# Row-max loads of both attention layers move from the sync engine's queue to the scalar engine's queue, behind the copy that fills their source

A Trainium2 kernel in raw Bass, reviewed for correctness before it was run.

## The reference

~~~python
import numpy as np
import jax
import jax.numpy as jnp
def _softmax(x, axis=-1):
    return jax.nn.softmax(x, axis=axis)
def _gelu(x):
    return jax.nn.gelu(x, approximate=True)
def _silu(x):
    return jax.nn.silu(x)
def _sigmoid(x):
    return jax.nn.sigmoid(x)
def _layernorm(x, axis=-1, eps=1e-05):
    m = jnp.mean(x, axis=axis, keepdims=True)
    v = jnp.var(x, axis=axis, keepdims=True)
    return (x - m) / jnp.sqrt(v + eps)
def _scatter_add(tgt, idx, src, axis=0):
    return tgt.at[idx].add(src)
def _segment_sum(src, seg, n):
    return jax.ops.segment_sum(src, seg, n)
kernel_name = 'mk_xattn_ffn_d2_seqx_r8_52f7ee'
def setup_inputs(seed: int=0):
    np.random.seed(seed)
    _w = jnp.asarray
    def _rec_inputs():
        import jax
        import jax.numpy as jnp
        _rk = jax.random.key(seed)
        x = -0.0002928 + 1 * jax.random.normal(jax.random.fold_in(_rk, 1), (8, 256, 128), jnp.float32)
        _lenS = 256 - jax.random.randint(jax.random.fold_in(_rk, 7), (8,), 0, max(1, 256 // 4) + 1, jnp.int32)
        _lenS2 = 256 - jax.random.randint(jax.random.fold_in(_rk, 8), (8,), 0, max(1, 256 // 4) + 1, jnp.int32)
        _ctx_1024P = jax.random.normal(jax.random.fold_in(_rk, 11), (8, 16, 128), jnp.float32)
        _ctx_1024c = jax.random.dirichlet(jax.random.fold_in(_rk, 511), 0.3 * jnp.ones((16,), jnp.float32), (8, 256))
        _ctx_1024t = jnp.einsum('bsk,bkd->bsd', _ctx_1024c, _ctx_1024P)
        _ctx_1024t = _ctx_1024t * jax.lax.rsqrt(jnp.mean(jnp.square(_ctx_1024t)) + 1e-12) * 0.953939
        ctx_1024 = -1.39393e-06 + 0.999914 * (_ctx_1024t + 0.3 * jax.random.normal(jax.random.fold_in(_rk, 611), (8, 256, 128), jnp.float32))
        _validS = jnp.arange(256)[None, :] < _lenS[:, None]
        _validS2 = jnp.arange(256)[None, :] < _lenS2[:, None]
        _causal = jnp.tril(jnp.ones((256, 256), dtype=bool))
        mask_Bx1xSxS2_ik1 = jnp.where(jnp.broadcast_to(_validS2[:, None, None, :], (8, 1, 256, 256)), 1, 0).astype(jnp.int32)
        return (x, ctx_1024, mask_Bx1xSxS2_ik1)
    x, ctx_1024, mask_Bx1xSxS2_ik1 = _rec_inputs()
    def _L0_xattn_setup():
        import jax, jax.numpy as jnp
        import numpy as np
        D_MODEL = 128
        HEADS = 16
        HEAD_DIM = D_MODEL // HEADS
        key = jax.random.key(seed)
        ks = jax.random.split(key, 11)
        B, S = (2, 256)
        scale = 1.0 / np.sqrt(D_MODEL)
        inp = {'Q': jax.random.normal(ks[0], (B, S, D_MODEL), jnp.float32), 'K': jax.random.normal(ks[1], (B, S, D_MODEL), jnp.float32), 'V': jax.random.normal(ks[2], (B, S, D_MODEL), jnp.float32), 'Wq': jax.random.normal(ks[3], (D_MODEL, D_MODEL), jnp.float32) * scale, 'bq': jnp.zeros((D_MODEL,), jnp.float32), 'Wk': jax.random.normal(ks[4], (D_MODEL, D_MODEL), jnp.float32) * scale, 'bk': jnp.zeros((D_MODEL,), jnp.float32), 'Wv': jax.random.normal(ks[5], (D_MODEL, D_MODEL), jnp.float32) * scale, 'bv': jnp.zeros((D_MODEL,), jnp.float32), 'Wo': jax.random.normal(ks[6], (D_MODEL, D_MODEL), jnp.float32) * scale, 'bo': jnp.zeros((D_MODEL,), jnp.float32)}
        return inp
    _L0_xattn_all = _L0_xattn_setup()
    _L0_xattn_in = {k: v for k, v in _L0_xattn_all.items() if k in ('Wq', 'bq', 'Wk', 'bk', 'Wv', 'bv', 'Wo', 'bo')}
    del _L0_xattn_all
    def _L0_ffn_setup():
        import jax, jax.numpy as jnp
        import numpy as np
        B, S, D_MODEL, D_HIDDEN = (4, 256, 128, 512)
        def act_quant(x):
            scale = 127.0 / jnp.clip(jnp.max(jnp.abs(x), axis=-1, keepdims=True), 1e-05)
            return jnp.clip(jnp.round(x * scale), -128, 127) / scale
        def weight_quant(w):
            scale = 1.0 / jnp.clip(jnp.mean(jnp.abs(w)), 1e-05)
            return jnp.clip(jnp.round(w * scale), -1, 1) / scale
        def bit_linear(x, w):
            xq = x + jax.lax.stop_gradient(act_quant(x) - x)
            wq = w + jax.lax.stop_gradient(weight_quant(w) - w)
            return jnp.einsum('bsd,hd->bsh', xq, wq)
        def depthwise_conv1d(x_bcl, w, b):
            y = jax.lax.conv_general_dilated(x_bcl, w, window_strides=(1,), padding=[(1, 1)], dimension_numbers=('NCH', 'OIH', 'NCH'), feature_group_count=x_bcl.shape[1])
            return y + b[None, :, None]
        key = jax.random.key(seed)
        ks = jax.random.split(key, 5)
        lim1 = 1.0 / np.sqrt(D_MODEL)
        lim2 = 1.0 / np.sqrt(D_HIDDEN)
        limc = 1.0 / np.sqrt(3.0)
        return {'x': jax.random.normal(ks[0], (B, S, D_MODEL), dtype=jnp.float32), 'w1': jax.random.uniform(ks[1], (D_HIDDEN, D_MODEL), jnp.float32, -lim1, lim1), 'conv_w': jax.random.uniform(ks[2], (D_HIDDEN, 1, 3), jnp.float32, -limc, limc), 'conv_b': jax.random.uniform(ks[3], (D_HIDDEN,), jnp.float32, -limc, limc), 'w2': jax.random.uniform(ks[4], (D_MODEL, D_HIDDEN), jnp.float32, -lim2, lim2)}
    _L0_ffn_all = _L0_ffn_setup()
    _L0_ffn_in = {k: v for k, v in _L0_ffn_all.items() if k in ('w1', 'conv_w', 'conv_b', 'w2')}
    del _L0_ffn_all
    def _L1_xattn_setup():
        import jax, jax.numpy as jnp
        import numpy as np
        NUM_HEADS = 16
        D_MODEL = 128
        DEPTH = D_MODEL // NUM_HEADS
        def _split_heads(x):
            B, S, _ = x.shape
            return x.reshape(B, S, NUM_HEADS, DEPTH).transpose(0, 2, 1, 3)
        key = jax.random.key(seed)
        ks = jax.random.split(key, 12)
        B, S = (4, 256)
        q = jax.random.normal(ks[0], (B, S, D_MODEL), dtype=jnp.float32)
        k = jax.random.normal(ks[1], (B, S, D_MODEL), dtype=jnp.float32)
        v = jax.random.normal(ks[2], (B, S, D_MODEL), dtype=jnp.float32)
        mask = jax.random.randint(ks[3], (B, 1, S, S), 0, 2, dtype=jnp.int32)
        sc = 1.0 / np.sqrt(D_MODEL)
        Wq = jax.random.normal(ks[4], (D_MODEL, D_MODEL), dtype=jnp.float32) * sc
        Wk = jax.random.normal(ks[5], (D_MODEL, D_MODEL), dtype=jnp.float32) * sc
        Wv = jax.random.normal(ks[6], (D_MODEL, D_MODEL), dtype=jnp.float32) * sc
        Wo = jax.random.normal(ks[7], (D_MODEL, D_MODEL), dtype=jnp.float32) * sc
        bq = jnp.zeros((D_MODEL,), jnp.float32)
        bk = jnp.zeros((D_MODEL,), jnp.float32)
        bv = jnp.zeros((D_MODEL,), jnp.float32)
        bo = jnp.zeros((D_MODEL,), jnp.float32)
        return {'query': q, 'key': k, 'value': v, 'mask': mask, 'Wq': Wq, 'bq': bq, 'Wk': Wk, 'bk': bk, 'Wv': Wv, 'bv': bv, 'Wo': Wo, 'bo': bo}
    _L1_xattn_all = _L1_xattn_setup()
    _L1_xattn_in = {k: v for k, v in _L1_xattn_all.items() if k in ('Wq', 'bq', 'Wk', 'bk', 'Wv', 'bv', 'Wo', 'bo')}
    del _L1_xattn_all
    def _L1_ffn_setup():
        import jax, jax.numpy as jnp
        import numpy as np
        H = 128
        EH = 512
        E = 8
        TOP_K = 2
        EPS = 1e-09
        key = jax.random.key(seed)
        k1, k2, k3, k4 = jax.random.split(key, 4)
        s_h = 1.0 / np.sqrt(H)
        s_eh = 1.0 / np.sqrt(EH)
        return {'hidden_states': jax.random.normal(k1, (4, 256, H), dtype=jnp.float32), 'router_w': jax.random.uniform(k2, (E, H), jnp.float32, -s_h, s_h), 'fc1_w': jax.random.uniform(k3, (E, EH, H), jnp.float32, -s_h, s_h), 'fc2_w': jax.random.uniform(k4, (E, H, EH), jnp.float32, -s_eh, s_eh)}
    _L1_ffn_all = _L1_ffn_setup()
    _L1_ffn_in = {k: v for k, v in _L1_ffn_all.items() if k in ('router_w', 'fc1_w', 'fc2_w')}
    del _L1_ffn_all
    return {'x': x, 'ctx_1024': ctx_1024, 'mask_Bx1xSxS2_ik1': mask_Bx1xSxS2_ik1, 'L0_xattn_Wq': _L0_xattn_in['Wq'], 'L0_xattn_bq': _L0_xattn_in['bq'], 'L0_xattn_Wk': _L0_xattn_in['Wk'], 'L0_xattn_bk': _L0_xattn_in['bk'], 'L0_xattn_Wv': _L0_xattn_in['Wv'], 'L0_xattn_bv': _L0_xattn_in['bv'], 'L0_xattn_Wo': _L0_xattn_in['Wo'], 'L0_xattn_bo': _L0_xattn_in['bo'], 'L0_ffn_w1': _L0_ffn_in['w1'], 'L0_ffn_conv_w': _L0_ffn_in['conv_w'], 'L0_ffn_conv_b': _L0_ffn_in['conv_b'], 'L0_ffn_w2': _L0_ffn_in['w2'], 'L1_xattn_Wq': _L1_xattn_in['Wq'], 'L1_xattn_bq': _L1_xattn_in['bq'], 'L1_xattn_Wk': _L1_xattn_in['Wk'], 'L1_xattn_bk': _L1_xattn_in['bk'], 'L1_xattn_Wv': _L1_xattn_in['Wv'], 'L1_xattn_bv': _L1_xattn_in['bv'], 'L1_xattn_Wo': _L1_xattn_in['Wo'], 'L1_xattn_bo': _L1_xattn_in['bo'], 'L1_ffn_router_w': _L1_ffn_in['router_w'], 'L1_ffn_fc1_w': _L1_ffn_in['fc1_w'], 'L1_ffn_fc2_w': _L1_ffn_in['fc2_w']}
def reference(x, ctx_1024, mask_Bx1xSxS2_ik1, L0_xattn_Wq, L0_xattn_bq, L0_xattn_Wk, L0_xattn_bk, L0_xattn_Wv, L0_xattn_bv, L0_xattn_Wo, L0_xattn_bo, L0_ffn_w1, L0_ffn_conv_w, L0_ffn_conv_b, L0_ffn_w2, L1_xattn_Wq, L1_xattn_bq, L1_xattn_Wk, L1_xattn_bk, L1_xattn_Wv, L1_xattn_bv, L1_xattn_Wo, L1_xattn_bo, L1_ffn_router_w, L1_ffn_fc1_w, L1_ffn_fc2_w):
    import jax
    import jax.numpy as jnp
    def _L0_xattn_ref(Q, K, V, Wq, bq, Wk, bk, Wv, bv, Wo, bo):
        import jax, jax.numpy as jnp
        import numpy as np
        D_MODEL = 128
        HEADS = 16
        HEAD_DIM = D_MODEL // HEADS
        B, S, _ = Q.shape
        def proj(x, W, b):
            y = x @ W.T + b
            return y.reshape(B, S, HEADS, HEAD_DIM).transpose(0, 2, 1, 3)
        q = proj(Q, Wq, bq)
        k = proj(K, Wk, bk)
        v = proj(V, Wv, bv)
        scores = jnp.einsum('bhqd,bhkd->bhqk', q, k) / jnp.sqrt(jnp.asarray(HEAD_DIM, q.dtype))
        weights = jax.nn.softmax(scores, axis=-1)
        ctx = jnp.einsum('bhqk,bhkd->bhqd', weights, v)
        concat = ctx.transpose(0, 2, 1, 3).reshape(B, S, D_MODEL)
        return concat @ Wo.T + bo
    def _L0_ffn_ref(x, w1, conv_w, conv_b, w2):
        import jax, jax.numpy as jnp
        import numpy as np
        B, S, D_MODEL, D_HIDDEN = (4, 256, 128, 512)
        def act_quant(x):
            scale = 127.0 / jnp.clip(jnp.max(jnp.abs(x), axis=-1, keepdims=True), 1e-05)
            return jnp.clip(jnp.round(x * scale), -128, 127) / scale
        def weight_quant(w):
            scale = 1.0 / jnp.clip(jnp.mean(jnp.abs(w)), 1e-05)
            return jnp.clip(jnp.round(w * scale), -1, 1) / scale
        def bit_linear(x, w):
            xq = x + jax.lax.stop_gradient(act_quant(x) - x)
            wq = w + jax.lax.stop_gradient(weight_quant(w) - w)
            return jnp.einsum('bsd,hd->bsh', xq, wq)
        def depthwise_conv1d(x_bcl, w, b):
            y = jax.lax.conv_general_dilated(x_bcl, w, window_strides=(1,), padding=[(1, 1)], dimension_numbers=('NCH', 'OIH', 'NCH'), feature_group_count=x_bcl.shape[1])
            return y + b[None, :, None]
        h = bit_linear(x, w1)
        h = depthwise_conv1d(h.transpose(0, 2, 1), conv_w, conv_b)
        h = h.transpose(0, 2, 1)
        h = jax.nn.silu(h)
        return bit_linear(h, w2)
    def _L1_xattn_ref(query, key, value, mask, Wq, bq, Wk, bk, Wv, bv, Wo, bo):
        import jax, jax.numpy as jnp
        import numpy as np
        NUM_HEADS = 16
        D_MODEL = 128
        DEPTH = D_MODEL // NUM_HEADS
        def _split_heads(x):
            B, S, _ = x.shape
            return x.reshape(B, S, NUM_HEADS, DEPTH).transpose(0, 2, 1, 3)
        B, Sq, _ = query.shape
        q = _split_heads(query @ Wq + bq)
        k = _split_heads(key @ Wk + bk)
        v = _split_heads(value @ Wv + bv)
        scale = 1.0 / jnp.sqrt(jnp.asarray(DEPTH, q.dtype))
        logits = jnp.einsum('bhqd,bhkd->bhqk', q, k) * scale
        logits = logits + mask.astype(logits.dtype) * -1000000000.0
        attn = jax.nn.softmax(logits, axis=-1)
        out = jnp.einsum('bhqk,bhkd->bhqd', attn, v)
        out = out.transpose(0, 2, 1, 3).reshape(B, Sq, D_MODEL)
        return out @ Wo + bo
    def _L1_ffn_ref(hidden_states, router_w, fc1_w, fc2_w):
        import jax, jax.numpy as jnp
        import numpy as np
        H = 128
        EH = 512
        E = 8
        TOP_K = 2
        EPS = 1e-09
        orig_shape = hidden_states.shape
        flat = hidden_states.reshape(-1, H)
        gate_logits = flat @ router_w.T
        gate_probs = jax.nn.softmax(gate_logits, axis=-1)
        topk_w, topk_idx = jax.lax.top_k(gate_probs, TOP_K)
        topk_w = topk_w / jnp.maximum(topk_w.sum(-1, keepdims=True), EPS)
        w_te = jnp.einsum('tke,tk->te', jax.nn.one_hot(topk_idx, E, dtype=topk_w.dtype), topk_w)
        out = jnp.zeros_like(flat)
        for e in range(E):
            h = jax.nn.silu(flat @ fc1_w[e].T)
            y = h @ fc2_w[e].T
            out = out + w_te[:, e:e + 1] * y
        return out.reshape(orig_shape)
    x = x + _L0_xattn_ref(_layernorm(x, axis=-1), ctx_1024, ctx_1024, L0_xattn_Wq, L0_xattn_bq, L0_xattn_Wk, L0_xattn_bk, L0_xattn_Wv, L0_xattn_bv, L0_xattn_Wo, L0_xattn_bo)
    x = x + _L0_ffn_ref(_layernorm(x, axis=-1), L0_ffn_w1, L0_ffn_conv_w, L0_ffn_conv_b, L0_ffn_w2)
    x = x + _L1_xattn_ref(_layernorm(x, axis=-1), ctx_1024, ctx_1024, mask_Bx1xSxS2_ik1, L1_xattn_Wq, L1_xattn_bq, L1_xattn_Wk, L1_xattn_bk, L1_xattn_Wv, L1_xattn_bv, L1_xattn_Wo, L1_xattn_bo)
    x = x + _L1_ffn_ref(_layernorm(x, axis=-1), L1_ffn_router_w, L1_ffn_fc1_w, L1_ffn_fc2_w)
    return x
_drawn_inputs = setup_inputs
def setup_inputs(seed=0):
    import zlib
    import numpy as np
    out = dict(_drawn_inputs(seed))
    spreads = {'L0_xattn_bq': (0.0, 0.372),
     'L0_xattn_bk': (0.0, 0.8),
     'L0_xattn_bv': (0.0, 0.1),
     'L0_xattn_bo': (0.0, 0.1),
     'L1_xattn_bq': (0.0, 0.294),
     'L1_xattn_bk': (0.0, 0.8),
     'L1_xattn_bv': (0.0, 0.1),
     'L1_xattn_bo': (0.0, 0.1)}
    factors = {}
    for name, (base, spread) in spreads.items():
        noise = np.random.default_rng([zlib.crc32(name.encode()), seed]).standard_normal(out[name].shape)
        drawn = base * np.exp(spread * noise) if base else spread * noise
        out[name] = jnp.asarray(drawn.astype(out[name].dtype))
    for name, factor in factors.items():
        out[name] = (out[name] * factor).astype(out[name].dtype)
    return out
~~~

## The kernel before

This version passed the check below.

Parts that the change does not touch are left out, as marked.

~~~python
import numpy as np
import concourse.bass as bass
from concourse import mybir
from contextlib import ExitStack
F32 = mybir.dt.float32
F32R = mybir.dt.float32r
BF16 = mybir.dt.bfloat16
I32 = mybir.dt.int32
U32 = mybir.dt.uint32
ALU = mybir.AluOpType
ACT = mybir.ActivationFunctionType
AX = mybir.AxisListType
P = 128
DMA = 16
LN_EPS = 1e-5
QUANT_EPS = 1e-5
ROUND = 1.5 * 2.0 ** 23
MASK_A, MASK_B = 625.0 * 512.0, 3125.0
assert MASK_A * MASK_B == 1e9
STEPS = {
    "pv": (5, 5),
    "router": (None, 1),
# ... lines 23 to 49 left out
AT = [{stage: steps[layer] for stage, steps in STEPS.items()} for layer in range(2)]
def build(nc, inp, out):
    NB, S, D = inp["x"].shape
    NT = S // P
    H = 16
    DH = D // H
    SETS, HPS = 4, 4
    HR = P // HPS
    FF = inp["L0_ffn_w1"].shape[0]
    FC = FF // P
    E, EH, _ = inp["L1_ffn_fc1_w"].shape
    EC = EH // P
    GT = 4
    NTT = NB * NT
    NG = NTT // GT
    NTOK = NTT * P
    EARLY_B = NB - 3
    PACK, PACKS = 4, 4
    RING = PACK * PACKS
    EARLY = (EARLY_B * S * 2 // P - (E - 1)) // PACK * PACK
    TILES = NTOK * 2 // P + E - 1
    LATE = TILES - EARLY
    ROW = D + 2
    WR = 3
    SLOTS = ((E - 1) * NTT + TILES + RING - 1) // RING * RING * P
    QSCALE = float(1.0 / np.sqrt(np.float32(DH)))
    assert D == P and DH * H == D and SETS * HPS == H
    with ExitStack() as ctx:
        def sb(name, shape, dt=F32):
            return ctx.enter_context(nc.sbuf_tensor(name, shape, dt))
        def sem(name):
            return ctx.enter_context(nc.semaphore(name))
        ps = ctx.enter_context(nc.psum_tensor("ps", [P, 8, 512], F32))
        BANKS_S = (0, 1)
        BANKS_T = (2, 3, 4)
        BANK_O = (5, 6)
        BANK_M = 7
        BANK_W = (0, 1)
        BANK_X = (2, 3, 4)
        BANKS_E = ((2, 3), (5, 6))
        BANK_XT = 2
        BANK_Y = (3, 4)
# ... lines 92 to 121 left out
        EW = 2 * EC * P
# ... lines 123 to 126 left out
        DA = DH + 1
# ... lines 128 to 166 left out
        NR = E + TILES
# ... lines 168 to 199 left out
        q_dram = [nc.dram_tensor(f"q_dram{r}", (H, HR, S), F32).ap() for r in range(2)]
        k_dram = [nc.dram_tensor(f"k_dram{r}", (H, 3 * DH, S), F32).ap() for r in range(2)]
        slots_dram = nc.dram_tensor("slots_dram", (SLOTS, ROW), F32).ap()
        y_dram = nc.dram_tensor("y_dram", (2 * NTOK, D), F32).ap()
# ... lines 204 to 325 left out
                last = eng.bn_stats(ln_st[:, i, :], x_tile(b, i))
            last.then_inc(s.st, 1)
            hold(eng, s.st, b * 2 + 1)
            if s is ln_f0 and b > 0:
                eng.wait_ge(s.xn, b)
            for i in range(NT):
                last = eng.bn_aggr(ln_mv[:, i, :], ln_st[:, i, :])
            last.then_inc(s.st, 1)
        def ln_power(eng, s, b):
            hold(eng, s.st, b * 2 + 2)
            eng.tensor_scalar(ln_ve[:, 0:NT], ln_mv[:, 0:NT, 1], LN_EPS, None, ALU.add).then_inc(s.rstd, 1)
            eng.wait_ge(s.rstd, b * 2 + 1)
            eng.tensor_tensor(ln_rstd[:, 0:NT], ln_ve[:, 0:NT], minus_half[:, 0:NT], ALU.pow).then_inc(s.rstd, 1)
        def ln_apply(eng, s, b, add_bias=None):
            eng.wait_ge(s.rstd, b * 2 + 2)
            eng.wait_ge(s.xT, b)
            for i in range(NT):
                last = eng.tensor_scalar(xn[:, i, :], x_tile(b, i), ln_mv[:, i, 0:1], ln_rstd[:, i:i + 1],
                                         ALU.subtract, ALU.mult)
            last.then_inc(s.xn, 1)
            if add_bias is not None:
                eng.wait_ge(s.xn, b + 1)
                eng.tensor_tensor(x_tiles(b), x_tiles(b),
                                  add_bias[:, None, :].to_broadcast([P, NT, D]), ALU.add).then_inc(s.q, 1)
        def quant_factors(eng, s, b):
            eng.wait_ge(s.xn, b + 1)
            eng.tensor_reduce(qa[:, :, 0], xn[:, :, :], AX.X, ALU.max, apply_absolute_value=True).then_inc(s.q, 1)
            eng.wait_ge(s.q, b * 6 + 1)
            eng.tensor_scalar(qa[:, :, 1], qa[:, :, 0], QUANT_EPS, 1.0 / 127.0, ALU.max, ALU.mult).then_inc(s.q, 1)
            eng.wait_ge(s.q, b * 6 + 2)
            eng.reciprocal(qa[:, :, 2], qa[:, :, 1]).then_inc(s.q, 1)
        def quantise_rows(eng, s, b):
            hold(eng, s.q, b * 6 + 3)
            for i in range(NT):
                last = eng.tensor_scalar(xn[:, i, :], xn[:, i, :], qa[:, i, 2:3], ROUND, ALU.mult, ALU.add)
            last.then_inc(s.q, 1)
            hold(eng, s.q, b * 6 + 4)
            eng.tensor_scalar(xn[:, :, :], xn[:, :, :], ROUND + 127.0, ROUND - 128.0, ALU.min, ALU.max).then_inc(s.q, 1)
            hold(eng, s.q, b * 6 + 5)
            for i in range(NT):
                last = eng.tensor_scalar(xn[:, i, :], xn[:, i, :], ROUND, qa[:, i, 1:2], ALU.subtract, ALU.mult)
            last.then_inc(s.q, 1)
        def xn_transposes(eng, s, b, bank, col, ready):
            eng.wait_ge(*ready)
            for i in range(NT):
                last = eng.transpose(ps[:, bank, col + i * P:col + (i + 1) * P], xn[:, i, :], ident[:, :])
            last.then_inc(s.xT, 1)
        def stack_loads(eng, a, b, r, half):
            sets = slice(2 * half, 2 * half + 2)
            q_src = q_dram[r].rearrange("(s j) w q -> (j w) s q", j=HPS)
            eng.dma_start(q_stack[r][:, sets, :].bitcast(F32), q_src[:, sets, :]).then_inc(a.stack[half], DMA)
            for j in range(HPS):
                k_src = k_dram[r].rearrange("(s j) w q -> j w s q", j=HPS)[j]
                eng.dma_start(k_blocks[r][j * HR + DH:(j + 1) * HR, sets, j, :].bitcast(F32),
                              k_src[:, sets, :]).then_inc(a.stack[half], DMA)
        def max_loads(eng, a, b, r, half):
            eng.wait_ge(a.mT_sb, b * 2 + half + 1)
            for part in range(2):
                eng.dma_start(q_stack[r][part:part + (HPS - 1) * HR + 1:HR, 2 * half:2 * half + 2, :].bitcast(F32),
                              maxT[part * HPS:(part + 1) * HPS, half, :, :]).then_inc(a.m_in[half], DMA)
        def context_load(eng, a, b):
            eng.dma_start(ctx_in[:, :, :], inp["ctx_1024"][bass.ds(b, 1)].rearrange("o (i p) d -> p (o i) d", p=P)
                          ).then_inc(a.ctx_in, DMA)
        def mask_load(eng, a, b):
            m_src = inp["mask_Bx1xSxS2_ik1"][bass.ds(b, 1)]
            eng.dma_start(mask_in[:, :, :], m_src.rearrange("o u (i p) k -> p (o u i) k", p=P)).then_inc(a.k_in, DMA)
        def expert_load(eng, e):
            eng.dma_start(fc_raw[e % 4][:, 0, :].rearrange("p (c d) -> p c d", c=EC),
                          inp["L1_ffn_fc1_w"][e].rearrange("(c p) d -> p c d", p=P)).then_inc(fc_loaded[e % 4], DMA)
            eng.dma_start(fc_raw[e % 4][:, 1, :], inp["L1_ffn_fc2_w"][e]).then_inc(fc_loaded[e % 4], DMA)
        def in_packs(s):
            return len([j for j in range(TILES) if j // PACK % PACKS == s])
        def pack_landed(j):
            g = j // PACK
            return landed[g % PACKS], (g // PACKS * PACK + min(PACK, TILES - g * PACK)) * DMA
        def table_values(eng, part, row):
            n = (EARLY, LATE)[part]
            top = ((E - 1) * EW, SLOTS - P)[row]
            _, values = nc.values_load_multi_w_load_instructions(
                t_tab[part][0:1, row, 0:n], engines=[eng.engine], min_val=0, max_val=top,
                skip_runtime_bounds_check_because="sums of counts that add up to two for each token")
            return values
        def attention_sync(eng, l, part, between={}):
            a = att[l]
            def body(b, r):
                if exists(b + 2) and (l == 1 or after(b, -2)):
                    if after(b, -2):
                        eng.wait_ge(a.cT_ps, b + 2)
                    else:
                        eng.wait_ge(att[0].cT_ps, NB)
                    context_load(eng, a, b + 2)
                    if l == 1:
                        if after(b, -2):
                            eng.wait_ge(a.k_q, b + 2)
                        mask_load(eng, a, b + 2)
                if exists(b + 1):
                    if exists(b - 1):
                        eng.wait_ge(a.t_ps, b * 16)
                    stack_loads(eng, a, b + 1, 1 - r, 1)
                if exists(b):
                    max_loads(eng, a, b, r, 1)
                if exists(b + 2):
                    eng.wait_ge(a.qk_lo, b + 3)
                    if after(b, -1):
                        for half in range(2):
                            eng.wait_ge(a.stack[half], (b + 1) * 5 * DMA)
                    elif l == 1:
                        for half in range(2):
                            eng.wait_ge(att[0].stack[half], NB * 5 * DMA)
                    eng.dma_start(q_dram[r][:, DH:HR, :].rearrange("h w q -> h (w q)"),
                                  qk_parts[:, 0:3, :].bitcast(F32).rearrange("p t q -> p (t q)")).then_inc(a.to_dram, DMA)
                    eng.dma_start(k_dram[r][:, :, :].rearrange("h w q -> h (w q)"),
                                  qk_parts[:, 3:6, :].bitcast(F32).rearrange("p t q -> p (t q)")).then_inc(a.to_dram, DMA)
                    hold(eng, a.to_dram, (b + 3) * 2 * DMA)
                    if exists(b):
                        eng.wait_ge(a.t_ps, b * 16 + 8)
                    else:
                        if l == 0:
                            eng.wait_ge(stack_zeroed, r + 1)
                            eng.wait_ge(zero_stored, 2 * DMA)
                        else:
                            eng.wait_ge(att[0].t_ps, NB * 16)
                    stack_loads(eng, a, b + 2, r, 0)
                if exists(b + 1):
                    max_loads(eng, a, b + 1, 1 - r, 0)
            bodies(eng, body, part, between)
        @block.sync
        def _(eng):
            x_src = inp["x"].rearrange("b (i p) d -> p (b i) d", p=P)
            def x_load(half):
                t = slice(half * NB * NT // 2, (half + 1) * NB * NT // 2)
                eng.dma_start(x_res[:, t, :], x_src[:, t, :]).then_inc(x_loaded[half], DMA)
            x_load(0)
            for n, w in enumerate("qkvo"):
                eng.dma_start(w_raw[:, n, :], inp[f"L0_xattn_W{w}"]).then_inc(w_loaded, DMA)
            context_load(eng, att[0], 0)
            x_load(1)
            for l in range(2):
                eng.dma_start(bq[l][:, :], inp[f"L{l}_xattn_bq"].rearrange("(p o) -> p o", o=1)).then_inc(bias_loaded, DMA)
                eng.dma_start(bk[l][:, :], inp[f"L{l}_xattn_bk"].rearrange("(p o) -> p o", o=1)).then_inc(bias_loaded, DMA)
                eng.dma_start(bv[l][:, :], inp[f"L{l}_xattn_bv"].rearrange("(p o) -> p o", o=1)).then_inc(bias_loaded, DMA)
                eng.dma_start(bo[l][:, :], inp[f"L{l}_xattn_bo"].partition_broadcast(P)).then_inc(bias_loaded, DMA)
            eng.wait_ge(const_ready, 2)
            for r in range(2):
                eng.dma_start(q_dram[r][:, 0:DH, :], zeros[:, :]).then_inc(zero_stored, DMA)
            for n, dst in enumerate((w_raw[:, 4, :], wk[1][:, :], wv[1][:, :], wo[1][:, :])):
                eng.dma_start(dst, inp[f"L1_xattn_W{'qkvo'[n]}"]).then_inc(w1_loaded, DMA)
            eng.dma_start(ffn_raw[:, 0, :, :], inp["L0_ffn_w1"].rearrange("(c p) d -> p c d", p=P)).then_inc(ffn_loaded, DMA)
            eng.dma_start(ffn_raw[:, 1, :, :], inp["L0_ffn_w2"].rearrange("d (c p) -> d c p", p=P)).then_inc(ffn_loaded, DMA)
            eng.dma_start(conv_w[:, :, :], inp["L0_ffn_conv_w"].rearrange("(c p) o k -> p (c o) k", p=P)).then_inc(ffn_loaded, DMA)
            eng.dma_start(conv_b[:, :], inp["L0_ffn_conv_b"].rearrange("(c p) -> p c", p=P),
                          allow_slow_non_contiguous=True).then_inc(ffn_loaded, DMA)
            eng.dma_start(router_raw[:, :], inp["L1_ffn_router_w"]).then_inc(ffn_loaded, DMA)
            attention_sync(eng, 0, "main 0")
            eng.wait_ge(consts, 1)
            eng.dma_start(slots_dram.rearrange("(p t r) w -> p t (r w)", p=P, r=RING),
                          x_ring[:, None, :, :].rearrange("p o r w -> p o (r w)").to_broadcast(
                              [P, SLOTS // P // RING, RING * ROW])).then_inc(zero_stored, DMA)
            eng.wait_ge(wT_ps, 6)
            eng.wait_ge(wT_sb, 2)
            for e in range(4):
                expert_load(eng, e)
            attention_sync(eng, 1, "head")
            attention_sync(eng, 1, "main 1")
            def rows_load(j, first):
                g = j // PACK
                if g >= PACKS and j % PACK == 0:
                    eng.wait_ge(y_out[g % PACKS], g // PACKS * PACK * DMA)
                eng.dma_start(x_ring[:, j % RING, :], slots_dram[bass.ds(first, P), :]).then_inc(landed[g % PACKS], DMA)
            a = att[1]
            eng.wait_ge(t_ready, 1)
            firsts = table_values(eng, 0, 1)
            eng.wait_ge(a.scattered, EARLY_B * 2 * NT * DMA)
            for j in range(EARLY):
                rows_load(j, firsts[j])
            eng.wait_ge(t_ready, 2)
            firsts = table_values(eng, 1, 1)
            eng.wait_ge(a.scattered, NB * 2 * NT * DMA)
            for j in range(EARLY, TILES):
                rows_load(j, firsts[j - EARLY])
            for s in range(PACKS):
                eng.wait_ge(y_out[s], in_packs(s) * DMA)
            y_src = y_dram.rearrange("(k p n) d -> p k (n d)", k=2, p=P)
            for g in range(NG):
                eng.dma_start(y_back[:, g, :, :], y_src[:, :, g * GT * D:(g + 1) * GT * D]).then_inc(landed[g], DMA)
            dst = out.rearrange("b (i p) d -> p (b i) d", p=P)
            for g in range(NG):
                eng.wait_ge(y_added, 2 * g + 2)
                eng.dma_start(dst[:, g * GT:(g + 1) * GT, :], x_res[:, g * GT:(g + 1) * GT, :]).then_inc(out_stored, DMA)
            eng.wait_ge(out_stored, NG * DMA)
        def route_members(eng, t, r):
            a = att[1]
            eng.wait_ge(a.r_top, 3 * t + 3)
            eng.tensor_tensor(r_gap[:, :], r_top[:, :, 0], r_top[:, :, 1], ALU.subtract).then_inc(a.r_gap, 1)
            if after(t, 0):
                eng.wait_ge(a.rank_ps, t)
            eng.tensor_tensor(r_member[r][:, :, :], r_pick[:, 0, :, :], r_pick[:, 1, :, :], ALU.add).then_inc(a.r_member, 1)
            eng.tensor_copy(r_before[r][:, 0, :], r_before[1 - r][:, NT, :])
            eng.wait_ge(a.r_member, t * 3 + 1)
            eng.tensor_tensor(r_before[r][:, 1, :], r_before[1 - r][:, NT, :], r_member[r][:, 0, :], ALU.add
                              ).then_inc(a.r_member, 1)
            eng.wait_ge(a.r_member, t * 3 + 2)
            eng.tensor_tensor(r_before[r][:, 2, :], r_before[r][:, 1, :], r_member[r][:, 1, :], ALU.add
                              ).then_inc(a.r_member, 1)
        def row_copies(eng, t, r):
            a = att[1]
            if after(t, 1):
                eng.wait_ge(a.scattered, (t - 1) * 2 * NT * DMA)
            for k in range(2):
                eng.tensor_copy(rows[:, r, k, :, D].bitcast(I32), ids[:, k, bass.ds(t * NT, NT)])
            eng.wait_ge(ln_a1.xn, t + 1)
            eng.tensor_copy(rows[:, r, 1, :, 0:D], rows[:, r, 0, :, 0:D]).then_inc(a.rows, 1)
        def route_weights(eng, t, r):
            a = att[1]
            eng.wait_ge(a.r_half, t + 1)
            for k in range(2):
                last = eng.tensor_scalar(rows[:, r, k, :, D + 1], r_gap[:, :], (0.5, -0.5)[k], 0.5, ALU.mult, ALU.add)
            last.then_inc(a.r_w, 1)
        def route_slots(eng, t, r):
            a = att[1]
            eng.wait_ge(a.rank_sb, t + 1)
            eng.tensor_tensor(r_place[:, :, :], r_rank[:, 0:NT, :], e_base[:, None, :].to_broadcast([P, NT, E]), ALU.add
                              ).then_inc(a.slot, 1)
            eng.wait_ge(a.slot, t * 7 + 1)
# ... lines 550 to 658 left out
                                  bo[0][:, None, :].to_broadcast([P, NB * NT, D]), ALU.add).then_inc(x_biased, 1)
            def routing_constants():
                eng.memset(x_ring[:, :, :], 1.0).then_inc(consts, 1)
                eng.memset(ones[:, :], 1.0)
                eng.memset(t_upto[:, :, :], 1.0)
                eng.memset(tri[:, :], 1.0).then_inc(consts, 1)
                eng.iota(ids[:, :, :], pattern=[[NTOK, 2], [1, NTT]], base=0, channel_multiplier=NTT)
                eng.iota(t_num[:, :], pattern=[[1, NR]], base=0, channel_multiplier=0).then_inc(consts, 1)
                eng.memset(r_before[1][:, :, :], 0.0)
                eng.tensor_scalar(e_base[:, :], iota_e[:, :], float(NTOK), None, ALU.mult).then_inc(consts, 1)
                eng.wait_ge(consts, 2)
                eng.affine_select(out=tri[:, :], in_=tri[:, :], compare_op=ALU.is_gt, fill=0.0, base=0,
                                  pattern=[[1, P]], channel_multiplier=-1).then_inc(consts, 1)
                eng.wait_ge(consts, 5)
                eng.tensor_copy(t_iota[:, :], t_num[:, :]).then_inc(consts, 1)
                eng.wait_ge(consts, 6)
                for w in range(2):
                    eng.tensor_scalar(t_limit[:, w, :], t_iota[:, 0:NTT], float(P), w * (P - 1.0), ALU.mult, ALU.add)
                eng.affine_select(out=t_upto[:, :, :], in_=t_upto[:, :, :], compare_op=ALU.is_ge, fill=0.0, base=0,
                                  pattern=[[1, E], [-1, E]], channel_multiplier=0).then_inc(consts, 1)
            def constants_and_bias():
                add_output_bias()
                routing_constants()
            attention_gpsimd(eng, 0, "main 0", {-2: constants_and_bias})
            attention_gpsimd(eng, 0, "tail")
            attention_gpsimd(eng, 1, "head")
            for b in range(NB):
                ln_power(eng, ln_f0, b)
                ln_apply(eng, ln_f0, b, bo[1])
            attention_gpsimd(eng, 1, "main 1")
            moe_gpsimd(eng)
        def ffn_silu(eng, b, r):
            if after(b, 0):
                eng.wait_ge(g_ps, b * NT)
            for c in range(FC):
                eng.wait_ge(h_ps, b * 2 + c // 2 + 1)
                last = eng.activation(f_act[:, c, :], hidden_ps(r, c), ACT.Silu, bias=conv_b[:, c:c + 1])
            last.then_inc(h_act, 1)
        def expert_copies(eng, e):
            for w in range(2):
                eng.wait_ge(fc_ps, 2 * e + w + 1)
                at = e * EW + w * EC * P
                eng.activation(experts[:, at:at + EC * P], ps[:, BANKS_E[e % 2][w], :], ACT.Copy).then_inc(fc_done, 1)
            if e + 4 < E:
                expert_load(eng, e + 4)
        def ffn_weight_copies(eng, k):
            eng.wait_ge(wT_ps, k + 2)
            bank = (BANK_X + BANK_O)[k]
            if k < 3:
                dst = w1T[:, k, :, :].rearrange("p c h -> p (c h)")
            else:
                dst = w2T[:, :, :].rearrange("p c h -> p (c h)") if k == 3 else routerT[:, :]
            eng.activation(dst, ps[:, bank, 0:dst.shape[-1]], ACT.Copy).then_inc(wT_sb, 1)
        def logits_copy(eng, t, r):
            a = att[1]
            eng.wait_ge(a.r_ps, t + 1)
            if after(t, 1):
                eng.wait_ge(a.r_top, 3 * (t - 1))
            eng.activation(r_log[r][:, :, :].rearrange("p i e -> p (i e)"), ps[:, BANK_M, 0:NT * E],
                           ACT.Copy).then_inc(a.r_log, 1)
        def gap_tanh(eng, t):
            a = att[1]
            eng.wait_ge(a.r_gap, t + 1)
            eng.activation(r_gap[:, :], r_gap[:, :], ACT.Tanh, scale=0.5).then_inc(a.r_half, 1)
        def router_input(eng, t):
            a = att[1]
            eng.wait_ge(ln_a1.xT, t + 1)
            if after(t, 0):
                eng.wait_ge(a.r_ps, t)
            eng.activation(r_x[:, :], ps[:, BANK_M, 0:S], ACT.Copy).then_inc(a.r_x, 1)
        def rank_copy(eng, t):
            a = att[1]
            eng.wait_ge(a.rank_ps, t + 1)
            if after(t, 0):
                eng.wait_ge(a.slot, t * 7)
            if t == EARLY_B:
                eng.wait_ge(t_ready, 1)
            eng.activation(r_rank[:, :, :].rearrange("p n e -> p (n e)"), ps[:, BANK_M, S:S + (NT + 1) * E],
                           ACT.Copy).then_inc(a.rank_sb, 1)
        def attention_scalar(eng, l, part, between={}):
            a, at = att[l], AT[l]
            s = (ln_a0, ln_a1)[l]
            def body(b, r):
                for n in range(H):
                    if exists(b):
                        eng.wait_ge(a.t_ps, b * 16 + n + 1)
                        if n % HPS == 0 and (n >= 8 or after(b, 0)):
                            eng.wait_ge(a.pv, b * 4 + n // HPS - 1)
                        eng.activation(probs[:, n // HPS % 2, n % HPS, :, :].rearrange("p k q -> p (k q)"),
                                       ps[:, head_bank(BANKS_T, n)[0], :], ACT.Exp).then_inc(a.p_sb, 1)
                    if l == 0 and n == at["a_x"] and exists(b - 2):
                        eng.wait_ge(s.xT, b - 1)
                        eng.activation(one(xnT_all, b - 2), ps[:, BANK_M, 0:S], ACT.Copy).then_inc(s.xs, 1)
                    if l == 1 and n == at["a_log"] and exists(b - 2):
                        logits_copy(eng, b - 2, r)
                    if n == at["a_ctx"] and exists(b + 2):
                        eng.wait_ge(a.cT_ps, b + 3)
                        eng.activation(ctxT[r][:, :], ps[:, misc_bank(l, b), 0:S], ACT.Copy).then_inc(a.cT_sb, 1)
                    if n == at["a_max1"] and exists(b):
                        max_copy(b, 1)
                    if n == at["a_out1"] and exists(b - 1):
                        out_copy(b - 1, 1)
                    if n == at["a_norm"] and exists(b - 1):
                        eng.wait_ge(a.nT_ps, b)
                        eng.activation(o_normT[:, :], ps[:, BANK_O[1], 0:S], ACT.Copy).then_inc(a.nT_sb, 1)
                    if n == at["a_v"] and exists(b + 1):
                        eng.wait_ge(a.v_ps, b + 2)
                        if exists(b - 1):
                            eng.wait_ge(a.pv, b * 4)
                        elif l == 1:
                            eng.wait_ge(att[0].pv, NB * 4)
                        eng.activation(v_heads[1 - r][:, :, :, 0:DH],
                                       ps[:, BANK_M, 0:NT * D].rearrange("p (i h d) -> p i h d", i=NT, d=DH),
                                       ACT.Copy).then_inc(a.v_sb, 1)
                    if n == at["a_qk"] and exists(b + 2):
                        eng.wait_ge(a.qk_ps, b + 3)
                        if after(b, -2):
                            eng.wait_ge(a.to_dram, (b + 2) * 2 * DMA)
                        elif l == 0:
                            eng.wait_ge(bias_ready, 2)
                        for w, bias in enumerate((bq[l], bk[l])):
                            last = eng.activation(qk_parts[:, 4 * w:4 * w + 2, :],
                                                  ps[:, misc_bank(l, b), None, w * S:(w + 1) * S].to_broadcast([P, 2, S]),
                                                  ACT.Identity, bias=bias[:, 0:1])
                        last.then_inc(a.qk_hi, 1)
                    if l == 1 and b == -1 and n % 2 == 1:
                        expert_copies(eng, n // 2)
                    if l == 0 and isinstance(b, int) and b == -1 and 9 <= n < 14:
                        ffn_weight_copies(eng, n - 9)
                    if l == 0 and isinstance(b, int) and b == NB and n == 5:
                        eng.wait_ge(a.pv, NB * 4 - 1)
                        ffn_silu(eng, 0, 0)
                    if l == 1 and n == 12 and exists(b - 2):
                        gap_tanh(eng, b - 2)
                    if n == at["a_out0"] and exists(b):
                        out_copy(b, 0)
                    if n == at["a_max0"] and exists(b + 1):
                        max_copy(b + 1, 0)
                    if l == 1 and n == at["a_mask"] and exists(b + 1):
                        eng.wait_ge(a.kT_ps, b + 2)
                        eng.activation(mask_k[1 - r][:, :, :].rearrange("p k q -> p (k q)"), ps[:, BANK_M, :],
                                       ACT.Copy, scale=-1.0 / MASK_A).then_inc(a.kT_sb, 1)
                    if l == 1 and n == at["a_x"] and exists(b - 1):
                        router_input(eng, b - 1)
                    if l == 1 and n == at["a_x"] and exists(b - 2):
                        rank_copy(eng, b - 2)
            def max_copy(b, half):
                eng.wait_ge(a.mT_ps, b * 2 + half + 1)
                if after(b, 0):
                    eng.wait_ge(a.m_in[half], b * 2 * DMA)
                elif l == 1:
                    eng.wait_ge(att[0].m_in[half], NB * 2 * DMA)
                bank = (BANK_M, BANK_O[0])[half]
                eng.activation(maxT[:, half, :, :].rearrange("p s q -> p (s q)"), ps[0:2 * HPS, bank, :],
                               ACT.Copy).then_inc(a.mT_sb, 1)
            def out_copy(b, half):
                eng.wait_ge(a.pv, b * 4 + 2 * half + 2)
                if after(b, 0):
                    eng.wait_ge(a.oT_ps, b * 2)
                eng.activation(o_raw[:, half, :], ps[:, BANK_O[half], 0:S], ACT.Copy).then_inc(a.o_sb, 1)
            bodies(eng, body, part, between)
        def moe_scalar(eng):
            a = att[1]
            def token_copy(j):
                eng.wait_ge(m_xT_ps, j + 1)
                if j >= 2:
                    eng.wait_ge(m_up, j - 1)
                eng.activation(m_xT[:, j % 2, :], ps[:, BANK_XT, 0:P], ACT.Copy).then_inc(m_xT_sb, 1)
            def silu(j):
                eng.wait_ge(m_up, j + 1)
                if j >= 2:
                    eng.wait_ge(m_y_ps, j - 1)
                eng.activation(m_h[:, j % 2, :, :].rearrange("p c t -> p (c t)"), ps[:, BANK_W[j % 2], :],
                               ACT.Silu).then_inc(m_act, 1)
            def y_copy(j):
                eng.wait_ge(m_y_ps, j + 1)
                eng.wait_ge(m_xT_ps, j + 1)
                eng.activation(x_ring[:, j % RING, 0:D], ps[:, BANK_Y[j % 2], 0:D], ACT.Copy,
                               scale=x_ring[:, j % RING, D + 1:D + 2]).then_inc(m_y_sb, 1)
            def step(j):
                if j + 2 < TILES:
                    token_copy(j + 2)
                if j + 1 < TILES:
                    silu(j + 1)
                y_copy(j)
            token_copy(0)
            eng.wait_ge(a.pv, NB * 4)
            eng.wait_ge(a.oT_ps, (NB - 1) * 2)
            eng.activation(o_raw[:, 1, :], ps[:, BANK_O[1], 0:S], ACT.Copy).then_inc(a.o_sb, 1)
            logits_copy(eng, NB - 2, 0)
            token_copy(1)
            silu(0)
            step(0)
            eng.wait_ge(a.nT_ps, NB)
            eng.activation(o_normT[:, :], ps[:, BANK_O[1], 0:S], ACT.Copy).then_inc(a.nT_sb, 1)
            gap_tanh(eng, NB - 2)
            step(1)
            rank_copy(eng, NB - 2)
            step(2)
            step(3)
            router_input(eng, NB - 1)
            step(4)
            logits_copy(eng, NB - 1, 1)
            step(5)
            step(6)
            gap_tanh(eng, NB - 1)
            rank_copy(eng, NB - 1)
            for j in range(7, TILES):
                step(j)
        def ffn_scalar(eng):
            def rounding(b):
                eng.wait_ge(g_stat, b * 5 + 5)
                eng.wait_ge(g_int, b * 2 * NT)
                for i in range(NT):
                    eng.activation(f_round[:, i, :], ps[:, 4 + i, :], ACT.Copy, scale=fa[:, 1, i:i + 1],
                                   bias=ROUND).then_inc(g_round, 1)
            def int_copy(b):
                for i in range(NT):
                    eng.wait_ge(gi_ps, b * NT + NT)
                    eng.wait_ge(fy_ps, b)
                    eng.activation(f_intT[:, i, :, :].rearrange("p c t -> p (c t)"),
                                   ps[:, 6, i * 256:(i + 1) * 256].bitcast(BF16), ACT.Copy).then_inc(gi_sb, 1)
            def xT_copy(b):
                eng.wait_ge(ln_f0.xT, b + 1)
                eng.activation(one(xnT_all, b), ps[:, 6, 0:S], ACT.Copy).then_inc(ln_f0.xs, 1)
            def step(b, r):
                if exists(b + 1):
                    ffn_silu(eng, b + 1, 1 - r)
                if exists(b - 1):
                    int_copy(b - 1)
                if exists(b):
                    rounding(b)
                if exists(b - 2):
                    xT_copy(b - 2)
            ffn_steps(eng, step, {NB - 2: lambda: attention_scalar(eng, 1, "head"),
                                  1: lambda: attention_scalar(eng, 0, "tail")})
            xT_copy(NB - 1)
        @block.scalar
        def _(eng):
            eng.wait_ge(wT_ps, 1)
            eng.activation(wq[0][:, :], ps[:, BANK_M, 0:D], ACT.Copy, scale=QSCALE)
            for n, w in enumerate((wk, wv, wo)):
                last = eng.activation(w[0][:, :], ps[:, BANK_M, (n + 1) * D:(n + 2) * D], ACT.Copy)
            last.then_inc(wT_sb, 1)
            eng.wait_ge(bias_loaded, 8 * DMA)
            for l in range(2):
                eng.activation(bq[l][:, :], bq[l][:, :], ACT.Copy, scale=QSCALE).then_inc(bias_ready, 1)
            eng.wait_ge(const_ready, 2)
            for l in range(2):
                eng.activation(bv_wide[:, l, :], zeros[:, 0:P], ACT.Identity, bias=bv[l][:, 0:1]).then_inc(bias_ready, 1)
            def pre_copies(half):
                for g in range(half * NB // 4, (half + 1) * NB // 4):
                    eng.wait_ge(ln_pre.xT, g + 1)
                    eng.activation(xnT_all[:, 2 * g:2 * g + 2, :].rearrange("p b t -> p (b t)"), ps[:, g, :],
                                   ACT.Copy).then_inc(ln_pre.xs, 1)
# ... lines 914 to 1270 left out
        def attention_tensor(eng, l, part, between={}):
# ... lines 1272 to 1274 left out
            M = BANK_M
# ... lines 1276 to 1602 left out
_INPUTS = (
# ... lines 1604 to 1609 left out
def kernel(**inputs):
# ... lines 1611 to 1614 left out
    for name in _INPUTS:
        a = np.ascontiguousarray(inputs[name])
        arrays[name] = a
        aps[name] = nc.dram_tensor(name, a.shape, mybir.dt.from_np(a.dtype), kind="ExternalInput").ap()
    out = nc.dram_tensor("out", inputs["x"].shape, F32, kind="ExternalOutput").ap()
# ... lines 1620 to 1623 left out
~~~

## The change

Each attention layer copies its transposed row maxima to `maxT` on the scalar engine, then loads them by DMA into spare rows of `q_stack` for the second score pass. The change issues those loads from the scalar engine straight after the copy, so they no longer queue behind the sync engine's context, DRAM round-trip and stack loads. The sync engine in turn no longer stops for the maxima and can start the next batch's loads sooner. Buffers, semaphores and counts are unchanged.

~~~diff
--- before.py
+++ after.py
@@ -421,10 +421,8 @@
                 if exists(b + 1):
                     if exists(b - 1):
                         eng.wait_ge(a.t_ps, b * 16)
                     stack_loads(eng, a, b + 1, 1 - r, 1)
-                if exists(b):
-                    max_loads(eng, a, b, r, 1)
                 if exists(b + 2):
                     eng.wait_ge(a.qk_lo, b + 3)
                     if after(b, -1):
                         for half in range(2):
@@ -445,10 +443,8 @@
                             eng.wait_ge(zero_stored, 2 * DMA)
                         else:
                             eng.wait_ge(att[0].t_ps, NB * 16)
                     stack_loads(eng, a, b + 2, r, 0)
-                if exists(b + 1):
-                    max_loads(eng, a, b + 1, 1 - r, 0)
             bodies(eng, body, part, between)
         @block.sync
         def _(eng):
             x_src = inp["x"].rearrange("b (i p) d -> p (b i) d", p=P)
@@ -754,9 +750,9 @@
                     if n == at["a_ctx"] and exists(b + 2):
                         eng.wait_ge(a.cT_ps, b + 3)
                         eng.activation(ctxT[r][:, :], ps[:, misc_bank(l, b), 0:S], ACT.Copy).then_inc(a.cT_sb, 1)
                     if n == at["a_max1"] and exists(b):
-                        max_copy(b, 1)
+                        max_copy(b, r, 1)
                     if n == at["a_out1"] and exists(b - 1):
                         out_copy(b - 1, 1)
                     if n == at["a_norm"] and exists(b - 1):
                         eng.wait_ge(a.nT_ps, b)
@@ -792,26 +788,27 @@
                         gap_tanh(eng, b - 2)
                     if n == at["a_out0"] and exists(b):
                         out_copy(b, 0)
                     if n == at["a_max0"] and exists(b + 1):
-                        max_copy(b + 1, 0)
+                        max_copy(b + 1, 1 - r, 0)
                     if l == 1 and n == at["a_mask"] and exists(b + 1):
                         eng.wait_ge(a.kT_ps, b + 2)
                         eng.activation(mask_k[1 - r][:, :, :].rearrange("p k q -> p (k q)"), ps[:, BANK_M, :],
                                        ACT.Copy, scale=-1.0 / MASK_A).then_inc(a.kT_sb, 1)
                     if l == 1 and n == at["a_x"] and exists(b - 1):
                         router_input(eng, b - 1)
                     if l == 1 and n == at["a_x"] and exists(b - 2):
                         rank_copy(eng, b - 2)
-            def max_copy(b, half):
+            def max_copy(b, r, half):
                 eng.wait_ge(a.mT_ps, b * 2 + half + 1)
                 if after(b, 0):
                     eng.wait_ge(a.m_in[half], b * 2 * DMA)
                 elif l == 1:
                     eng.wait_ge(att[0].m_in[half], NB * 2 * DMA)
                 bank = (BANK_M, BANK_O[0])[half]
                 eng.activation(maxT[:, half, :, :].rearrange("p s q -> p (s q)"), ps[0:2 * HPS, bank, :],
                                ACT.Copy).then_inc(a.mT_sb, 1)
+                max_loads(eng, a, b, r, half)
             def out_copy(b, half):
                 eng.wait_ge(a.pv, b * 4 + 2 * half + 2)
                 if after(b, 0):
                     eng.wait_ge(a.oT_ps, b * 2)
~~~

## The check

The check is the build for the chip, then a run in the instruction-level simulator with its race detector on. The run must end, and the outputs must be finite and agree with the reference within bounds. The ways it can end:

A. it passes
B. a data race: two accesses to the same memory (SBUF, PSUM or DRAM) that nothing orders, a PSUM bank conflict among them
C. a semaphore race: a wait that different increments can meet, or an increment or clear that is not ordered with a wait and can change what the wait sees
D. deadlock or hang: instructions wait on each other for ever, whether the build finds the cycle, the simulator stops, or the run times out
E. NaN or inf turns up in an output or on the way
F. wrong values: finite, but they differ from the reference by more than the check allows
G. a read of memory that was never written or still holds another tile's data, or an access out of bounds
H. the build refuses the kernel: no space, an operand or instruction that the hardware rules do not allow, or a check of the builder such as low-precision accumulation
I. the chip stops the program with an error

## The review, before the run

**Moved DMA: source and destination.** `max_copy` writes `maxT[:, half]`, and `max_loads` still waits `a.mT_sb, b * 2 + half + 1` before reading it. The scalar engine produces those counts in order: (b,1) gives 2b+2 and (b+1,0) gives 2b+3. Reuse of `maxT` is held by `a.m_in[half], b * 2 * DMA`, and across layers by `att[0].m_in[half], NB * 2 * DMA`. Two DMAs of 16 per half and batch match those counts. Safe.

**Slot index.** Sync used `(b, r, 1)` and `(b + 1, 1 - r, 0)`; the new calls pass the same values. Both calls of the local `max_copy` shown are updated. Safe.

**`q_stack` rows.** `stack_loads` writes all partitions, including rows 0 and 1 of each 32-row block, and `max_loads` then overwrites those rows.
- The order must come from stack semaphore, first score pass, maxima, `mT_ps`, copy, `mT_sb`. This chain does not need a shared queue.
- The later overwrite by `stack_loads(b+2, r, 0)` waits `a.t_ps, b * 16 + 8`. The half-1 load waits `a.t_ps, b * 16`. The second pass should consume `m_in` before either count.

**Build and hang.** The scalar engine already issues DMAs through `expert_load`. There is no cast. The added wait is for an activation already issued on the same engine, so no cycle appears.

**What sync loses.** The two removed calls each contained a wait on `mT_sb`, so every later sync instruction had inherited it. The steady state still has the `t_ps` waits. The start does not, because `if exists(b - 1): eng.wait_ge(a.t_ps, b * 16)` is skipped at b = -1 and b = 0. Layer 0, trip by trip:
- b = -1: `stack_loads(0, 0, 1)` starts five DMAs, which take `stack[1]` from 0 to 80. Then come `qk_lo >= 2`, the DRAM stores with their own `to_dram` wait, and `stack_loads(1, 1, 0)`. The old code then waited for `mT_sb >= 1`.
- b = 0: `cT_ps >= 2`, then `stack_loads(1, 1, 1)` starts five more DMAs on the same `stack[1]`, taking it to 160. Sync itself waits for `stack[1] >= 80` only after that.

In the old code `mT_sb >= 1` meant that the tensor engine had transposed batch 0's first-half maxima. By then it had probably passed its own wait on `stack[1]` for head 8. Now `qk_lo >= 2` and `cT_ps >= 2` stand between the two groups. Both come from projecting batch 1, which probably precedes head 8 in that trip.

If so, increments from batch 1 can help meet a wait for 80 meant for batch 0. The Trainium skill's DMA page warns of exactly this: two DMAs in flight on one semaphore make an intermediate count ambiguous, and completion is not FIFO per issuing engine. The `to_dram` wait therefore does not prove that the earlier stack loads landed. Layer 1 starts the same way: its `att[0].t_ps` wait says nothing about `att[1].stack[1]`.

For half 0 the same trip already relied on `qk_lo`, so that pair is unchanged. In the steady state, `t_ps` reaching b*16 should follow the tensor engine's wait for batch b's second half, so those trips look sound.

**Other sync work.** The `qk_parts` store already worked at b = -2 with no maxima wait, so `qk_lo` covers its data. The `q_dram` reuse depends on the same `stack` waits. Row loads depend on `t_ready` and `scattered`.

**Numerics and shapes.** The values, access patterns and dtypes are unchanged.

The place deserving least trust is the second-half stack load at b = 0. The doubt left is the omitted tensor and vector order: if head 8's wait precedes the batch-1 projection, or `qk_lo` comes late on the vector engine, the order survives.

A 0.40, B 0.07, C 0.47, D 0.02, E 0.01, F 0.01, G 0.01, H 0.01, I 0.00

Forecast: C

## The result

The version failed with a semaphore race.

~~~text
SemaphoreRace: SP (I-112) increments semaphore 157:a0_stack_half1 from 80 to 96 and is not ordered after PE (I-5799)'s wait for it >= 80, which can be met by SP (I-94) (incremented it to 32), SP (I-95) (incremented it to 48), SP (I-96) (incremented it to 64), SP (I-97) (incremented it to 80) and also by SP (I-95) (incremented it to 48), SP (I-96) (incremented it to 64), SP (I-97) (incremented it to 80) and this update: on hardware the wait may pass after either.
~~~

## The repair

A later version passed the same check. Against the failing version:

~~~diff
--- before.py
+++ after.py
@@ -415,18 +415,20 @@
                         eng.wait_ge(att[0].cT_ps, NB)
                     context_load(eng, a, b + 2)
                     if l == 1:
                         if after(b, -2):
                             eng.wait_ge(a.k_q, b + 2)
                         mask_load(eng, a, b + 2)
                 if exists(b + 1):
                     if exists(b - 1):
                         eng.wait_ge(a.t_ps, b * 16)
+                    elif exists(b):
+                        eng.wait_ge(a.mT_sb, 1)
                     stack_loads(eng, a, b + 1, 1 - r, 1)
                 if exists(b + 2):
                     eng.wait_ge(a.qk_lo, b + 3)
                     if after(b, -1):
                         for half in range(2):
                             eng.wait_ge(a.stack[half], (b + 1) * 5 * DMA)
                     elif l == 1:
                         for half in range(2):
                             eng.wait_ge(att[0].stack[half], NB * 5 * DMA)
~~~

## Why

**What the change took from sync.** `max_loads` begins with `eng.wait_ge(a.mT_sb, b * 2 + half + 1)`. Moving both calls to the scalar engine removed the DMAs from the sync queue and also removed that wait. The call that mattered is the one at the end of the sync body, `max_loads(eng, a, b + 1, 1 - r, 0)`. On the trip b = -1 it waited for `mT_sb` to reach 0 * 2 + 0 + 1 = 1.

**The increments.** Each `stack_loads` call issues five DMAs on `a.stack[half]`: one for `q_stack` and four for `k_blocks`. For layer 0, half 1:
- On trip b = -1, `stack_loads(eng, a, b + 1, 1 - r, 1)` loads batch 0 and takes the semaphore from 0 to 80.
- On trip b = 0, the same line loads batch 1. The first of its DMAs to count takes it from 80 to 96.

The reported step from 80 to 96 is the sixth increment, so I-112 belongs to the second call. PE's wait for 80 asks for batch 0's five loads.

**How the wait becomes ambiguous.** The message gives two ways to reach 80. One is the first increment to 16 (not named) plus I-94, I-95, I-96 and I-97. The other is that first increment plus I-95, I-96, I-97 and I-112. Both are five times 16, and in the second I-94 has not counted. PE could then pass, as the checker judges it, while one of batch 0's loads has not counted.

**Why nothing ordered them.** In code order, sync goes from the first group of five to `qk_lo >= 2`, the DRAM stores, the `to_dram` hold, the `stack_zeroed` and `zero_stored` waits and batch 1's half-0 loads. At b = 0 it then waits for `cT_ps >= 2`. The `t_ps` wait sits under `if exists(b - 1)` and is skipped at b = 0. The result shows that none of the remaining waits follows PE's wait for 80. Sync's own wait for `stack[1] >= 80` stands after the second group has been issued.

**The repair.** The lines that matter are `elif exists(b): eng.wait_ge(a.mT_sb, 1)`. They run where `exists(b)` holds and `exists(b - 1)` does not, which is b = 0. They put back the same wait value that the removed call had supplied at the end of trip b = -1.

`mT_sb` reaches 1 when the scalar engine finishes the first `max_copy`, which itself waits on `mT_ps`. The passing check shows that this chain follows PE's wait for 80. Batch 1's half-1 loads are therefore not issued until PE has passed, and no later increment can help meet the wait. This is a cure by real ordering and not a silencing of the check.

**What has nothing to do with it.**
- Issuing `max_loads` from the scalar engine and passing `r` into `max_copy` both survive in the passing version.
- The other removed call, `max_loads(eng, a, b, r, 1)`, stood after the racing `stack_loads` in the same trip, so on trip 0 it could not have ordered it.
- Later trips keep the `t_ps` wait of `b * 16` and pass without change.

**Not settled.** PE's code is left out, so the exact place of its wait is known only through the check. The repair also adds the wait in layer 1, because `attention_sync` serves both layers. Whether layer 1 would have raced without it is not run. In the failing version sync's own wait for 80 at b = 0, which stands after the second group is issued, looks open to the same mixing, but the tool printed nothing about it.

## On a chip

The harm to fear is PE beginning scores on half-1 `q_stack` or `k_blocks` data that has not landed; the Trainium skill's DMA page reports stale reads on trn2 when two DMAs in flight share one semaphore. The window may be small or closed, because the `to_dram` hold lies between the two groups and that page makes a semaphore write land after earlier writes from the same DMA engine; how many engines those stores use is not shown, and nothing was run on a chip.

## The review in hindsight

The forecast was right. The deciding step was to ask what the sync engine lost besides the DMAs: "each contained a wait on `mT_sb`, so every later sync instruction had inherited it". The review then walked the first trips, where the `t_ps` wait is skipped, and counted `stack[1]` from 0 to 80 to 160. The tool's 80 to 96 is the first increment of that second group, and the repair restores the `mT_sb >= 1` that the review named.

Its two open guesses were marked "probably": that PE passes its `stack[1]` wait before batch 0's first-half maxima, and that batch 1's projection comes earlier than that wait. The passing versions bear out the first and the failure fits the second, though PE's code is not printed.

One sentence claims too much: "The `to_dram` wait therefore does not prove that the earlier stack loads landed." Lack of FIFO completion alone does not give that "therefore". The same page makes the semaphore write follow earlier writes from each engine it uses, so the answer depends on how many engines the stores use. The review did not work that out. The verdict did not turn on it, since even with the hold the checker found two sets of increments that can meet PE's wait.

## What to carry to other kernels

When an instruction moves to another engine, list the waits that move with it and ask which later instructions on the old engine relied on them. Check the first trips separately, because a guard such as `if exists(b - 1)` can skip the wait that protects the steady state. Where two groups of DMAs count on one semaphore, check for each wait on the first group's total whether increments of the second group can help meet it, and what holds the second group back until the first is known to have landed.
